# Reassignment of PSUM banks for the row-tiled attention mix, with the vector u moved to SBUF and the waits of the last groups rewritten

A Trainium2 kernel in raw Bass, reviewed for correctness before it was run.

## The reference

~~~python
import numpy as np
import jax
import jax.numpy as jnp
def _softmax(x, axis=-1):
    return jax.nn.softmax(x, axis=axis)
def _gelu(x):
    return jax.nn.gelu(x, approximate=True)
def _silu(x):
    return jax.nn.silu(x)
def _sigmoid(x):
    return jax.nn.sigmoid(x)
def _layernorm(x, axis=-1, eps=1e-05):
    m = jnp.mean(x, axis=axis, keepdims=True)
    v = jnp.var(x, axis=axis, keepdims=True)
    return (x - m) / jnp.sqrt(v + eps)
def _scatter_add(tgt, idx, src, axis=0):
    return tgt.at[idx].add(src)
def _segment_sum(src, seg, n):
    return jax.ops.segment_sum(src, seg, n)
kernel_name = 'mk_adj_resnorm_d1_adj_r2_e5d22d'
def setup_inputs(seed: int=0):
    np.random.seed(seed)
    _w = jnp.asarray
    def _rec_inputs():
        import jax
        import jax.numpy as jnp
        _gk = jax.random.key(seed)
        x = 0.0002141 + 1 * jax.random.normal(jax.random.fold_in(_gk, 1), (128, 64, 384), jnp.float32)
        _a = jax.random.bernoulli(jax.random.fold_in(_gk, 2), 0.125, (128, 64, 64))
        _a = jnp.logical_or(_a, jnp.swapaxes(_a, -1, -2))
        _a = jnp.logical_or(_a, jnp.eye(64, dtype=bool))
        adj = _a.astype(jnp.int32)
        return (x, adj)
    x, adj = _rec_inputs()
    def _L0_gnn_setup():
        import jax, jax.numpy as jnp
        import numpy as np
        B, S, HID, DEP, DS, NTYPES = (8, 128, 384, 64, 384, 45)
        NEG = -1000000000.0
        key = jax.random.key(seed)
        ks = jax.random.split(key, 10)
        sc = lambda fan_in: 1.0 / np.sqrt(fan_in)
        return {'h': jax.random.normal(ks[0], (B, S, HID), dtype=jnp.float32), 'dep_type_matrix': jax.random.randint(ks[1], (B, S, S), 0, NTYPES), 'dep_emb_table': jax.random.normal(ks[2], (NTYPES, DEP), dtype=jnp.float32), 'W1_w': jax.random.normal(ks[3], (HID + DEP, DS), dtype=jnp.float32) * sc(HID + DEP), 'W1_b': jnp.zeros((DS,), dtype=jnp.float32), 'W2_w': jax.random.normal(ks[4], (HID + DEP, DS), dtype=jnp.float32) * sc(HID + DEP), 'W2_b': jnp.zeros((DS,), dtype=jnp.float32), 'gcn_w': jax.random.normal(ks[5], (HID, HID), dtype=jnp.float32) * sc(HID), 'gcn_b': jnp.zeros((HID,), dtype=jnp.float32), 'Wo_w': jax.random.normal(ks[6], (DS, HID), dtype=jnp.float32) * sc(DS), 'Wo_b': jnp.zeros((HID,), dtype=jnp.float32)}
    _L0_gnn_all = _L0_gnn_setup()
    _L0_gnn_in = {k: v for k, v in _L0_gnn_all.items() if k in ('dep_emb_table', 'W1_w', 'W1_b', 'W2_w', 'W2_b', 'gcn_w', 'gcn_b', 'Wo_w', 'Wo_b')}
    del _L0_gnn_all
    return {'x': x, 'adj': adj, 'L0_gnn_dep_emb_table': _L0_gnn_in['dep_emb_table'], 'L0_gnn_W1_w': _L0_gnn_in['W1_w'], 'L0_gnn_W1_b': _L0_gnn_in['W1_b'], 'L0_gnn_W2_w': _L0_gnn_in['W2_w'], 'L0_gnn_W2_b': _L0_gnn_in['W2_b'], 'L0_gnn_gcn_w': _L0_gnn_in['gcn_w'], 'L0_gnn_gcn_b': _L0_gnn_in['gcn_b'], 'L0_gnn_Wo_w': _L0_gnn_in['Wo_w'], 'L0_gnn_Wo_b': _L0_gnn_in['Wo_b']}
def reference(x, adj, L0_gnn_dep_emb_table, L0_gnn_W1_w, L0_gnn_W1_b, L0_gnn_W2_w, L0_gnn_W2_b, L0_gnn_gcn_w, L0_gnn_gcn_b, L0_gnn_Wo_w, L0_gnn_Wo_b):
    import jax
    import jax.numpy as jnp
    def _L0_gnn_ref(h, dep_type_matrix, dep_emb_table, W1_w, W1_b, W2_w, W2_b, gcn_w, gcn_b, Wo_w, Wo_b):
        import jax, jax.numpy as jnp
        import numpy as np
        B, S, HID, DEP, DS, NTYPES = (8, 128, 384, 64, 384, 45)
        NEG = -1000000000.0
        adj = dep_type_matrix != 0
        dep_emb = dep_emb_table[dep_type_matrix]
        hi_t = jnp.einsum('bid,de->bie', h, W1_w[:HID])[:, :, None, :] + jnp.einsum('bijd,de->bije', dep_emb, W1_w[HID:]) + W1_b
        hj_t = jnp.einsum('bjd,de->bje', h, W2_w[:HID])[:, None, :, :] + jnp.einsum('bijd,de->bije', dep_emb, W2_w[HID:]) + W2_b
        relevance = jnp.sum(hi_t * hj_t, axis=-1)
        masked = jnp.where(adj, relevance, NEG)
        A = jax.nn.softmax(masked, axis=2)
        h_syn = h
        for _ in range(1):
            aggregated = jnp.einsum('bij,bjd->bid', A, h_syn)
            h_syn = jax.nn.relu(aggregated @ gcn_w + gcn_b)
        return h_syn @ Wo_w + Wo_b
    x = _layernorm(x + _L0_gnn_ref(x, adj, L0_gnn_dep_emb_table, L0_gnn_W1_w, L0_gnn_W1_b, L0_gnn_W2_w, L0_gnn_W2_b, L0_gnn_gcn_w, L0_gnn_gcn_b, L0_gnn_Wo_w, L0_gnn_Wo_b), axis=-1)
    return x
_drawn_inputs = setup_inputs
def setup_inputs(seed=0):
    import zlib
    import numpy as np
    out = dict(_drawn_inputs(seed))
    spreads = {'L0_gnn_W1_b': (0.0, 0.1),
     'L0_gnn_W2_b': (0.0, 0.1),
     'L0_gnn_gcn_b': (0.0, 0.1),
     'L0_gnn_Wo_b': (0.0, 0.1)}
    factors = {}
    for name, (base, spread) in spreads.items():
        noise = np.random.default_rng([zlib.crc32(name.encode()), seed]).standard_normal(out[name].shape)
        drawn = base * np.exp(spread * noise) if base else spread * noise
        out[name] = jnp.asarray(drawn.astype(out[name].dtype))
    for name, factor in factors.items():
        out[name] = (out[name] * factor).astype(out[name].dtype)
    return out
~~~

## The kernel before

This version failed with a data race:

~~~text
PsumBankConflict: PSUM bank conflict (core 0): PE WRITE(banks) and the earlier PE WRITE(banks) both use PSUM bank 6, partitions 0-31, and nothing orders them: the earlier instruction is PE instruction #135 and engine PE is only synchronized with PE instructions through #117. PSUM collision: two Tensor Engine matmuls from different row tiles (stationary operands at SBUF partitions 0 and 64, tiling mode 64x64) write the same PSUM bank quadrant (partitions 0-63 and 0-63) without ordering. The PE array runs different row tiles of one tiling mode concurrently; on trn2 this is NRT error 1004 (PSUM_COLLISION) at 4 or more fp32 columns per matmul and silently wrong sums at 1-2 columns. Order the two with a semaphore wait, or put them on different banks. (neuron-cc's scheduler fences such pairs, in a pass concourse does not run; Tile serializes the accesses to each PSUM bank.)
Prior Instruction I-444 :  PE Matmult out=[dt.float32@banks_set+3264:[[4096, 64], [1, 64]]] in=[dt.float32@at_sb_set+192:[[256, 64], [1, 64]], dt.float32@x_sb_set+1408:[[3072, 64], [1, 64]]] start_tensor_calc=True stop_tensor_calc=True tile_size=(64, 64) tile_position=(0, 0) 
Current Instruction I-462 :  PE Matmult out=[dt.float32@banks_set+3328:[[4096, 64], [1, 64]]] in=[dt.float32@at_sb_set+16384:[[256, 64], [1, 64]], dt.float32@x_sb_set+196864:[[3072, 64], [1, 64]]] start_tensor_calc=True stop_tensor_calc=True tile_size=(64, 64) tile_position=(64, 0) 
~~~

Parts that the change does not touch are left out, as marked.

~~~python
from contextlib import ExitStack
import concourse.bass as bass
from concourse import mybir
F32 = mybir.dt.float32
F32R = mybir.dt.float32r
I32 = mybir.dt.int32
ALU = mybir.AluOpType
ACT = mybir.ActivationFunctionType
AX_X = mybir.AxisListType.X
AX_XY = mybir.AxisListType.XY
P = 128
NEG = 1.0e9
EPS = 1e-5
WARM_UP = 384, 384, 384
def gnn_layernorm_kernel(nc, x, x_t, adj, adj_t, edge, biases, w1_t, w2_t, gcn_w, wo_w, wo_b, out):
    HID, TOKENS = x_t.shape
    NODES = adj.shape[2]
    EDIM, NTYPES = edge.shape[0], edge.shape[1] - 2 * HID
    C = HID // P
    PAIRS = 4
    GT = PAIRS * P
    GROUPS = TOKENS // GT
    HALVES = PAIRS // 2
    MIX = PAIRS * NODES
    LAST = GROUPS - 1
    assert 2 * NODES == P and GROUPS % 2 == 0 and GROUPS >= 4
    x_rows = x.rearrange("b n d -> (b n) d").rearrange("(g q p) d -> g p q d", q=PAIRS, p=P)
    out_rows = out.rearrange("b n d -> (b n) d").rearrange("(g q p) d -> g p q d", q=PAIRS, p=P)
    xt_cols = x_t.rearrange("(c p) (g t) -> g p c t", p=P, t=GT)
    adj_rows = adj.rearrange("(g e n) i j -> g e i n j", e=2, n=PAIRS)
    x_pair = x.rearrange("b n d -> (b n) d").rearrange("(m p) d -> m p d", p=P)
# ... lines 32 to 35 left out
    with ExitStack() as ctx:
        def sb(name, shape, dt=F32):
            return ctx.enter_context(nc.sbuf_tensor(name, shape, dt))
        def sem(name):
            return ctx.enter_context(nc.semaphore(name))
        xt_hi = sb("xt_hi", [P, 2, C, GT], F32R)
        xt_lo = sb("xt_lo", [P, 2, C, GT], F32R)
        wo_hi = sb("wo_hi", [P, C, HID], F32R)
        wo_lo = sb("wo_lo", [P, C, HID], F32R)
        z_hi = sb("z_hi", [P, C, GT], F32R)
        z_lo = sb("z_lo", [P, C, GT], F32R)
        sb("gap0", [P, 48])
        m_hi = sb("m_hi", [P, C, HID], F32R)
        m_lo = sb("m_lo", [P, C, HID], F32R)
        hs_hi = sb("hs_hi", [P, C, GT], F32R)
        hs_lo = sb("hs_lo", [P, C, GT], F32R)
        gcn_hi = sb("gcn_hi", [P, C, HID], F32R)
        gcn_lo = sb("gcn_lo", [P, C, HID], F32R)
# ... lines 54 to 58 left out
        w1e_sb, w2e_sb = edge_sb[0:EDIM, NTYPES:], edge_sb[EDIM:2 * EDIM, NTYPES:]
        bias_sb = sb("bias_sb", [P, 3 * C])
        b1_sb, b2_sb, gb_sb = (bias_sb[:, n * C:(n + 1) * C] for n in range(3))
        ngb_sb = sb("ngb_sb", [P, C])
        wob_sb = sb("wob_sb", [P, HID])
        gcn_sb = sb("gcn_sb", [P, C, HID])
        wo_sb = sb("wo_sb", [P, C, HID])
        c1_sb = sb("c1_sb", [P, C])
        c2_sb = sb("c2_sb", [P, C])
        c12_sb = sb("c12_sb", [P, C])
        r_sb = sb("r_sb", [P, C])
        k_sb = sb("k_sb", [P, 1])
        xt_sb = sb("xt_sb", [P, 2, C, GT])
        x_sb = sb("x_sb", [P, 2, PAIRS, HID])
        adj_sb = sb("adj_sb", [P, 2, PAIRS, NODES], I32)
        neg_sb = sb("neg_sb", [P, 2, PAIRS, NODES])
        gt_sb = sb("gt_sb", [P, C, GT])
        less_sb = sb("less_sb", [P, C, GT])
        xu_row = sb("xu_row", [P, PAIRS])
        srow = sb("srow", [P, PAIRS])
        rel = sb("rel", [P, PAIRS, NODES])
        nmax = sb("nmax", [P, PAIRS])
        prob = sb("prob", [P, PAIRS, NODES])
        psum_row = sb("psum_row", [P, PAIRS])
        rsum = sb("rsum", [P, PAIRS])
        attn = sb("attn", [P, C, P])
        weights = sb("weights", [P, PAIRS, NODES])
        at_sb = sb("at_sb", [P, MIX])
        hs_sb = sb("hs_sb", [P, C, P])
        y_sb = sb("y_sb", [P, 2, PAIRS, HID])
        stats = sb("stats", [P, PAIRS, 6])
        mv = sb("mv", [P, 3 * PAIRS, 2])
        veps = sb("veps", [P, 3 * PAIRS])
        mhalf = sb("mhalf", [P, 3 * PAIRS])
        eps_sb = sb("eps_sb", [P, 3 * PAIRS])
        rstd = sb("rstd", [P, 3 * PAIRS])
        nmr = sb("nmr", [P, 3 * PAIRS])
# ... lines 96 to 107 left out
        k_all = sb("k_all", [P, NTYPES])
        xu_sb = sb("xu_sb", [P, NTYPES])
        xr_sb = sb("xr_sb", [P, NTYPES])
        onehot = sb("onehot", [P, NODES, NTYPES])
        pick_u = sb("pick_u", [P, NODES])
        pick_r = sb("pick_r", [P, P])
        edges = sb("edges", [P, NODES])
        products = onehot[:].rearrange("p m t -> p (m t)")[:, 0:PAIRS * HID].rearrange("p (q d) -> p q d", d=HID)
        banks = ctx.enter_context(nc.psum_tensor("banks", [P, 8, 512], F32))
        bank = [banks[:, i, :] for i in range(8)]
        score = bank[0]
        GEMM_BANK = [bank[2], bank[3], bank[1]]
        PROJ_BANK = bank[4:7]
        PROJ1_BANK = bank[1:4]
        M_BANK = bank[4:7]
        U_BANK = bank[7]
        C_BANK = bank[1], bank[2]
        WARM_BANK = bank[3]
        MIX_BANK = ((4, 4, 6), (5, 5, 6))
        BLOCKS = 0, 2, 1
        K_AT = C * NODES
        edge_loaded = [sem(f"edge_loaded{i}") for i in range(2)]
        emb_ready = sem("emb_ready")
        bias_loaded = sem("bias_loaded")
        w12_loaded = [sem(f"w12_loaded{c}") for c in range(C)]
        gcn_loaded = sem("gcn_loaded")
        wob_loaded = sem("wob_loaded")
        wo_loaded = sem("wo_loaded")
        xt0_loaded = sem("xt0_loaded")
        xt_loaded = [sem(f"xt_loaded{i}") for i in range(2)]
        x_loaded = [sem(f"x_loaded{i}") for i in range(2)]
        y_loaded = [sem(f"y_loaded{i}") for i in range(2)]
        adj_loaded = [sem(f"adj_loaded{i}") for i in range(2)]
        stored = [sem(f"stored{i}") for i in range(2)]
        max_zero = sem("max_zero")
        adjmax = sem("adjmax")
        rowmax_ready = sem("rowmax_ready")
# ... lines 145 to 149 left out
        warm_zero = sem("warm_zero")
        attn_zero = sem("attn_zero")
        ones_ready = sem("ones_ready")
        c_mm = sem("c_mm")
        ngb_ready = sem("ngb_ready")
        c12_sb_ready = sem("c12_sb_ready")
        c2_ready = sem("c2_ready")
        c1_ready = sem("c1_ready")
        xt0_hi = sem("xt0_hi")
        xt0_lo = sem("xt0_lo")
        m_mm = sem("m_mm")
        m_hi_ready = sem("m_hi_ready")
        m_lo_ready = sem("m_lo_ready")
        rk_mm = sem("rk_mm")
        rk_ready = sem("rk_ready")
        gcn_hi_ready = sem("gcn_hi_ready")
        gcn_lo_ready = sem("gcn_lo_ready")
        u_mm = sem("u_mm")
        wo_hi_ready = sem("wo_hi_ready")
        wo_lo_ready = sem("wo_lo_ready")
        xhi = sem("xhi")
        xlo = sem("xlo")
        negm = sem("negm")
        xb = sem("xb")
        proj_mm = sem("proj_mm")
        gt_ready = sem("gt_ready")
        score_mm = sem("score_mm")
        gemm_mm = sem("gemm_mm")
        xu_ready = sem("xu_ready")
        srow_ready = sem("srow_ready")
        masked = sem("masked")
        expd = sem("expd")
        normed = sem("normed")
        turn_mm = sem("turn_mm")
        at_ready = sem("at_ready")
        mix_begun = sem("mix_begun")
        mix_mm = sem("mix_mm")
# ... lines 187 to 189 left out
        less_ready = sem("less_ready")
        hslo = sem("hslo")
        out_mm = sem("out_mm")
        added = sem("added")
        statd = sem("statd")
        aggrd = sem("aggrd")
# ... lines 196 to 218 left out
        pair_turn_mm = sem("pair_turn_mm")
        pair_at_ready = sem("pair_at_ready")
        pair_mix_mm = sem("pair_mix_mm")
        pair_hs_ready = sem("pair_hs_ready")
        pair_out_mm = sem("pair_out_mm")
        pair_y = sem("pair_y")
        pair_aggr = sem("pair_aggr")
        pair_veps = sem("pair_veps")
        pair_rstd = sem("pair_rstd")
        pair_y_ready = sem("pair_y_ready")
        pair_stored = sem("pair_stored")
        def is_general(eng):
            eng.wait_ge(general_ready, 1)
            return eng.value_load(general[0:1, 0:1], min_val=0, max_val=1) > 0
        def f32(ap):
            return ap.bitcast(F32)
        def out_bank(g, q):
            if static(g, LAST - 2) and HALVES <= q:
                return bank[7]
            if static(g, LAST - 1):
                return bank[(7, 1, 5, 6)[q]]
            if static(g, LAST):
                return bank[(7, 1, 2, 3)[q]]
            return bank[(1, 2, 3, 1)[q]]
        def gemm_bank(g):
            return bank[2:5] if static(g, LAST) else GEMM_BANK
        def column(g, q):
            return q + PAIRS * max(g - (LAST - 2), 0) if isinstance(g, int) else q
        def y_home(g, slot):
            if static(g, LAST):
                return xt_sb[:, 0].rearrange("p c t -> p (c t)").rearrange("p (q d) -> p q d", d=HID)
            return y_sb[:, slot]
        def hs_home(g):
            return (xt_hi[:, 0], xt_lo[:, 0]) if static(g, LAST - 1) else (hs_hi, hs_lo)
        def mixed(f):
            if f == C - 1:
                halves = bank[MIX_BANK[0][f]][:, 0:GT].rearrange("p (h t) -> p h t", h=2)
            else:
                halves = banks[:, MIX_BANK[0][f]:MIX_BANK[1][f] + 1, MIX * f:MIX * (f + 1)]
            return halves.rearrange("p h (q n) -> p h q n", n=NODES)
        def mix_at(f, h):
            return MIX * (h if f == C - 1 else f)
        def by_graph(row):
            return row.rearrange("p (q h n) -> p h q n", h=2, n=NODES)
        def run(eng, body):
            body(0, 0)
            body(1, 1)
            with eng.Fori(0, (GROUPS - 4) // 2) as i:
                body(2 * i + 2, 0)
                body(2 * i + 3, 1)
            body(LAST - 1, 0)
            body(LAST, 1)
        def static(g, n):
            return isinstance(g, int) and g == n
        def before(g, n):
            return not isinstance(g, int) or g < n
        def half(g, slot):
            return g // 2 if isinstance(g, int) else (g - slot) // 2
        STORES = [HALVES * (GROUPS // 2), HALVES * (GROUPS // 2 - 1) + PAIRS]
        block = ctx.enter_context(nc.Block())
        @block.sync
        def _(sp):
# ... lines 281 to 286 left out
            for c in range(C):
                sp.dma_start(w2t_sb[:, c, 0:HID], w2_t[c * P:(c + 1) * P]).then_inc(w12_loaded[c], 16)
            sp.dma_start(xt_sb[:, 0, :, 0:GT // 2], xt_cols[0][:, :, 0:GT // 2]).then_inc(xt0_loaded, 16)
            sp.dma_start(xt_sb[:, 0, :, GT // 2:GT], xt_cols[0][:, :, GT // 2:GT]).then_inc(xt_loaded[0], 16)
            sp.dma_start(x_sb[:, 0], x_rows[0]).then_inc(x_loaded[0], 16)
            load_adj(0, 0)
            sp.dma_start(xt_sb[:, 1], xt_cols[1]).then_inc(xt_loaded[1], 16)
            sp.dma_start(gcn_sb[:], gcn_w.rearrange("(c p) n -> p c n", p=P)).then_inc(gcn_loaded, 16)
            sp.dma_start(x_sb[:, 1], x_rows[1]).then_inc(x_loaded[1], 16)
            sp.dma_start(wo_sb[:], wo_w.rearrange("(c p) n -> p c n", p=P)).then_inc(wo_loaded, 16)
            load_adj(1, 1)
# ... lines 298 to 300 left out
            def body(g, par):
                if not static(g, 0) and before(g, LAST):
                    sp.wait_ge(mix_mm, g)
                    sp.dma_start(x_sb[:, 1 - par], x_rows[g + 1]).then_inc(x_loaded[1 - par], 16)
                if before(g, GROUPS - 2):
                    sp.wait_ge(score_mm, g + 1)
                    sp.wait_ge(xlo, g + 1)
# ... lines 308 to 310 left out
                    load_adj(g + 2, par)
                elif static(g, LAST - 1):
                    sp.wait_ge(score_mm, g + 1)
                    sp.wait_ge(xlo, g + 1)
                    sp.dma_start(y_home(LAST, 1), x_rows[LAST]).then_inc(y_loaded[1], 16)
                if static(g, 0) or static(g, 1):
                    return
                if static(g, LAST):
                    for h in range(HALVES):
                        sp.wait_ge(y_end, h + 1)
                        sp.dma_start(out_rows[g - 2][:, 2 * h:2 * h + 2], y_sb[:, par, 2 * h:2 * h + 2]).then_inc(stored[par], 16)
                    for h in range(HALVES):
                        sp.wait_ge(y_end, h + 3)
                        sp.dma_start(out_rows[g - 1][:, 2 * h:2 * h + 2], y_sb[:, 1 - par, 2 * h:2 * h + 2]).then_inc(stored[1 - par], 16)
                    return
                for h in range(HALVES):
                    sp.wait_ge(y_ready, HALVES * (g - 2) + h + 1)
                    sp.dma_start(out_rows[g - 2][:, 2 * h:2 * h + 2], y_sb[:, par, 2 * h:2 * h + 2]).then_inc(stored[par], 16)
                sp.wait_ge(stored[par], 1 + 16 * HALVES * half(g, par))
                sp.dma_start(y_sb[:, par], x_rows[g]).then_inc(y_loaded[par], 16)
            run(sp, body)
            for q in range(PAIRS):
                if q < HALVES:
                    sp.wait_ge(y_end, q + 5)
                else:
                    sp.wait_ge(y_ready, HALVES * (LAST - 2) + q - 1)
                sp.dma_start(out_rows[LAST][:, q], y_home(LAST, 1)[:, q]).then_inc(stored[1], 16)
            again = is_general(sp)
            for slot in range(2):
                sp.wait_ge(stored[slot], 1 + 16 * STORES[slot])
            with sp.If(again):
                sp.sem_inc(pair_stored, 1)
                with sp.Fori(0, TOKENS // P) as n:
                    sp.wait_ge(pair_stored, 1 + 16 * n)
                    sp.dma_start(xt_sb[:, 0, :, 0:P], xt_pair[n]).then_inc(pair_xt_loaded, 16)
                    sp.dma_start(x_sb[:, 0, 0, :], x_pair[n]).then_inc(pair_x_loaded, 16)
                    sp.dma_start(adj_sb[:, 0, 0, :], adj_pair[n]).then_inc(pair_adj_loaded, 16)
                    sp.dma_start(adj_sb[:, 1, 0, :], adjt_pair[n]).then_inc(pair_adj_loaded, 16)
# ... lines 349 to 352 left out
        def _(pe):
# ... lines 354 to 357 left out
            def proj(g, par, into=PROJ_BANK, parts=range(C * C)):
                for part in parts:
                    f, c = part // C, part % C
                    fs = slice(f * P, (f + 1) * P)
                    mm = three(into[f][:, 0:GT], m_hi[:, c, fs], m_lo[:, c, fs],
                               xt_hi[:, par, c, :], xt_lo[:, par, c, :], c == 0, c == C - 1)
                    if c == C - 1:
                        mm.then_inc(proj_mm, 1)
            def score_stage(g, par):
                pe.wait_ge(gt_ready, C * (g + 1))
                for n in range(PAIRS):
                    for c in range(C):
                        for e in range(2):
                            q, h = HALVES * e + n // 2, n % 2
                            ts = slice(q * P + h * NODES, q * P + (h + 1) * NODES)
                            mm = pe.matmul(score[e * NODES:(e + 1) * NODES, n * NODES:(n + 1) * NODES],
                                           gt_sb[:, c, ts], xt_sb[:, par, c, ts], start=(c == 0), stop=(c == C - 1))
                mm.then_inc(score_mm, 1)
            def gemm(g):
                for f in range(C):
                    fs = slice(f * P, (f + 1) * P)
                    if not (static(g, 0) or static(g, LAST)):
                        pe.wait_ge(added, PAIRS * (g - 1) + f + 2)
                    for n, c in enumerate(BLOCKS):
                        if f == 0:
                            pe.wait_ge(zlo, C * g + n + 1)
                        mm = three(gemm_bank(g)[f][:, 0:GT], gcn_hi[:, c, fs], gcn_lo[:, c, fs],
                                   z_hi[:, c, :], z_lo[:, c, :], n == 0, n == C - 1)
                    mm.then_inc(gemm_mm, 1)
            def turned(q):
                at = q % HALVES * P + q // HALVES * NODES
                return slice(at, at + NODES)
            def turn(g):
                pe.wait_ge(normed, 2 * (g + 1))
                for v in range(HALVES):
                    mm = pe.transpose(score[:, v * P:(v + 1) * P],
                                      weights[:, 2 * v:2 * v + 2, :].rearrange("p h n -> p (h n)"), ident[:])
                mm.then_inc(turn_mm, 1)
            def mix(g, par):
                pe.wait_ge(at_ready, g + 1)
                if static(g, 0):
                    pe.wait_ge(gt_ready, C)
                elif not static(g, LAST):
                    pe.wait_ge(gt_ready, C * (g + 2))
                pe.sem_inc(mix_begun, 1)
                def pass_of(*streams):
                    for q in range(PAIRS):
                        for f, h in streams:
                            at = mix_at(f, h)
                            rows = slice(h * NODES, (h + 1) * NODES)
                            for e in range(2):
                                mm = pe.matmul(
                                    bank[MIX_BANK[h][f]][e * NODES:(e + 1) * NODES, at + q * NODES:at + (q + 1) * NODES],
                                    x_sb[rows, par, q, f * P + e * NODES:f * P + (e + 1) * NODES],
                                    at_sb[rows, turned(q)], start=True, stop=True)
                    return mm
                pass_of((0, 1), (2, 0))
                pass_of((1, 1), (0, 0))
                pass_of((2, 1), (1, 0)).then_inc(mix_mm, 1)
            def out(g, q):
                if static(g, LAST):
                    pe.wait_ge(hslo, C * GROUPS)
                    pe.wait_ge(added, PAIRS * (g - 1) + (1, 2, 2, 2)[q])
                elif static(g, LAST - 1):
                    pe.wait_ge(hslo, C * (g + 1))
                    pe.wait_ge(added, PAIRS * g)
                elif q == PAIRS - 1:
                    pe.wait_ge(added, PAIRS * g + (3 if static(g, LAST - 2) else 1))
                else:
                    pe.wait_ge(hslo, C * (g + 1))
                ts = slice(q * P, (q + 1) * P)
                high, low = hs_home(g)
                for n, c in enumerate(BLOCKS):
                    mm = three(out_bank(g, q)[:, 0:HID], high[:, c, ts], low[:, c, ts], wo_hi[:, c, :], wo_lo[:, c, :],
                               n == 0, n == C - 1)
                mm.then_inc(out_mm, 1)
            def warm(n):
                pe.matmul(WARM_BANK[:, 0:n], zero[:].to_broadcast([P, P]), zero[:].to_broadcast([P, n]),
                          start=True, stop=True)
            pe.wait_ge(warm_zero, 1)
            for n in WARM_UP:
                warm(n)
            def m_stage(c):
                pe.wait_ge(w12_loaded[c], 32)
                for d in range(C):
                    mm = pe.matmul(M_BANK[d][:, 0:HID], w1t_sb[:, c, d * P:(d + 1) * P], w2t_sb[:, c, :],
                                   start=(c == 0), stop=(c == C - 1))
                    if c == C - 1:
                        mm.then_inc(m_mm, 1)
            def r_stage(d):
                for c in range(C):
                    for e in range(2):
                        at = d * P + e * NODES
                        pe.matmul(score[e * NODES:(e + 1) * NODES, d * NODES:(d + 1) * NODES],
                                  w2t_sb[:, c, at:at + NODES], c1_sb[:, c:c + 1].to_broadcast([P, NODES]),
                                  start=(c == 0), stop=(c == C - 1))
            m_stage(0)
# ... lines 455 to 465 left out
            for c in range(C):
                mm = pe.matmul(U_BANK[:, 0:HID], c2_sb[:, c:c + 1].to_broadcast([P, P]), w1t_sb[:, c, :],
                               start=(c == 0), stop=(c == C - 1))
            mm.then_inc(u_mm, 1)
# ... lines 470 to 482 left out
            def body(g, par):
                if not static(g, 0):
                    mix(g - 1, 1 - par)
                score_stage(g, par)
# ... lines 487 to 492 left out
                if static(g, 1):
                    pe.wait_ge(gcn_lo_ready, 1)
                elif static(g, LAST):
                    out(g - 2, 2)
                else:
                    out(g - 2, 3)
                gemm(g - 1)
# ... lines 500 to 518 left out
            pe.wait_ge(rowmax_ready, 1)
            pe.wait_ge(at_ready, GROUPS)
            pe.transpose(score[0:1, 0:P], row_max[:], ident[:]).then_inc(rowmax_mm, 1)
            with pe.If(is_general(pe)):
# ... lines 523 to 573 left out
        def _(act):
# ... lines 575 to 603 left out
            for c in range(C):
                act.copy(xt_hi[:, 0, c, 0:GT // 2], xt_sb[:, 0, c, 0:GT // 2]).then_inc(xt0_hi, 1)
            act.wait_ge(xt_loaded[0], 16)
            act.copy(xt_hi[:, 0, :, GT // 2:GT], xt_sb[:, 0, :, GT // 2:GT]).then_inc(xhi, 1)
            for d in range(C):
                act.wait_ge(m_mm, d + 1)
# ... lines 610 to 630 left out
            def hidden(g):
                if static(g, 0):
                    act.wait_ge(ngb_ready, 1)
                else:
                    act.wait_ge(hslo, C * g)
                for f in range(C):
                    act.wait_ge(gemm_mm, C * g + f + 1)
                    act.activation(hs_home(g)[0][:, f, :], gemm_bank(g)[f][:, 0:GT], ACT.Relu,
                                   bias=gb_sb[:, f:f + 1]).then_inc(hshi, 1)
                    act.wait_ge(hshi, C * g + f + 1)
                    act.activation(less_sb[:, f, :], f32(hs_home(g)[0][:, f, :]), ACT.Identity,
                                   bias=ngb_sb[:, f:f + 1]).then_inc(less_ready, 1)
            def body(g, par):
                if not static(g, 0):
                    split_z(g - 1)
                weigh(g)
                if before(g, LAST - 1):
                    split_x(g + 2, par)
                if not static(g, 0):
                    hidden(g - 1)
                act.wait_ge(turn_mm, g + 1)
                act.copy(at_sb[:], score[:, 0:MIX]).then_inc(at_ready, 1)
                if before(g, LAST):
                    project_out(g + 1, PROJ1_BANK if static(g, 0) else PROJ_BANK)
                    row_terms(g + 1)
                else:
                    split_z(g)
                    normalise_last(LAST - 2, 1, 1, (0, 1))
# ... lines 659 to 662 left out
            normalise_last(LAST - 1, 0, 3, (2, 3))
            for q in range(HALVES):
                normalise_last(LAST, 1, q + 4, (q,))
            with act.If(is_general(act)):
                with act.Fori(0, TOKENS // P) as n:
                    act.wait_ge(pair_rel, 5 * (n + 1))
                    act.activation(prob[:, 0, :], rel[:, 0, :], ACT.Exp, bias=nmax[:, 0:1],
                                   accum_out=psum_row[:, 0:1]).then_inc(pair_exp, 1)
                    act.wait_ge(pair_turn_mm, n + 1)
                    act.copy(at_sb[:, 0:P], score[:, P:2 * P]).then_inc(pair_at_ready, 1)
                    act.wait_ge(pair_mix_mm, n + 1)
                    for f in range(C):
                        a = act.activation(hs_sb[:, f, 0:P], bank[5][:, f * P:(f + 1) * P], ACT.Relu,
                                           bias=gb_sb[:, f:f + 1])
                    a.then_inc(pair_hs_ready, 1)
        @block.vector
        def _(dve):
            def row_products(g, slot):
                dve.wait_ge(x_loaded[slot], 16 * (half(g, slot) + 1))
                if not static(g, 0):
                    dve.wait_ge(srow_ready, g)
                for q in range(PAIRS):
                    a = dve.scalar_tensor_tensor(products[:, q, :], x_sb[:, slot, q, :], 1.0, U_BANK[:, 0:HID], ALU.mult, ALU.mult,
                                                 accum_out=xu_row[:, q:q + 1])
                a.then_inc(xu_ready, 1)
            def add_x(g, slot, q):
                if q == 0:
                    dve.wait_ge(xb, g + 1)
                dve.wait_ge(out_mm, PAIRS * g + q + 1)
                dve.tensor_tensor(y_home(g, slot)[:, q, :], out_bank(g, q)[:, 0:HID], y_home(g, slot)[:, q, :],
                                  ALU.add).then_inc(added, 1)
            def statistics(g, slot, q):
                dve.wait_ge(added, PAIRS * g + q + 1)
                dve.bn_stats(stats[:, q, :], y_home(g, slot)[:, q, :]).then_inc(statd, 1)
            def residual(g, slot, q):
                add_x(g, slot, q)
                statistics(g, slot, q)
            def moments(g, pairs):
                for q in pairs:
                    a = dve.bn_aggr(mv[:, column(g, q), :], stats[:, q, :])
                a.then_inc(aggrd, 1)
            def normalise(g, slot, n, pairs):
                dve.wait_ge(rstd_ready, n)
                for q in pairs:
                    at = column(g, q)
                    a = dve.tensor_scalar(y_home(g, slot)[:, q, :], y_home(g, slot)[:, q, :], mv[:, at, 0:1], rstd[:, at:at + 1],
                                          ALU.subtract, ALU.mult)
                a.then_inc(y_ready, 1)
            dve.memset(zero[:], 0.0).then_inc(warm_zero, 1)
# ... lines 712 to 716 left out
            dve.wait_ge(bias_loaded, 16)
            dve.tensor_scalar(ngb_sb[:], gb_sb, -1.0, None, ALU.mult).then_inc(ngb_ready, 1)
            dve.wait_ge(c_mm, 1)
            dve.tensor_tensor(c2_sb[:], C_BANK[1][:, 0:C * NODES:NODES], b2_sb, ALU.add).then_inc(c2_ready, 1)
            dve.tensor_tensor(c1_sb[:], C_BANK[0][:, 0:C * NODES:NODES], b1_sb, ALU.add).then_inc(c1_ready, 1)
            dve.wait_ge(c2_ready, 1)
            dve.wait_ge(c1_ready, 1)
            dve.tensor_tensor(c12_sb[:], c1_sb[:], c2_sb[:], ALU.mult).then_inc(c12_sb_ready, 1)
            for c in range(C):
                dve.wait_ge(xt0_hi, c + 1)
                dve.tensor_tensor(xt_lo[:, 0, c, 0:GT // 2], xt_sb[:, 0, c, 0:GT // 2],
                                  f32(xt_hi[:, 0, c, 0:GT // 2]), ALU.subtract).then_inc(xt0_lo, 1)
            for d in range(C):
                dve.wait_ge(m_hi_ready, d + 1)
                dve.tensor_tensor(m_lo[:, d, :], M_BANK[d][:, 0:HID], f32(m_hi[:, d, :]),
                                  ALU.subtract).then_inc(m_lo_ready, 1)
            dve.wait_ge(rk_mm, 1)
            dve.tensor_copy(r_sb[:], score[:, 0:K_AT:NODES]).then_inc(rk_ready, 1)
            dve.tensor_reduce(k_sb[:], score[:, K_AT:K_AT + C], AX_X, ALU.add).then_inc(rk_ready, 1)
            dve.wait_ge(u_mm, 1)
            row_products(0, 0)
            dve.wait_ge(gcn_hi_ready, 1)
            dve.tensor_tensor(gcn_lo[:], gcn_sb[:], f32(gcn_hi[:]), ALU.subtract).then_inc(gcn_lo_ready, 1)
            def most(slot):
                dve.tensor_tensor(adj_max[:], adj_max[:], adj_sb[:, slot], ALU.max).then_inc(adjmax, 1)
            def low_z(g):
                for n, f in enumerate(BLOCKS):
                    dve.wait_ge(zhi, C * g + n + 1)
                    for h in range(HALVES):
                        a = dve.tensor_tensor(by_graph(z_lo[:, f, :])[:, h], mixed(f)[:, h],
                                              by_graph(f32(z_hi[:, f, :]))[:, h], ALU.subtract)
                    a.then_inc(zlo, 1)
            def low_hidden(g, f):
                dve.wait_ge(less_ready, C * g + f + 1)
                dve.scalar_tensor_tensor(hs_home(g)[1][:, f, :], gemm_bank(g)[f][:, 0:GT], ngb_sb[:, f:f + 1],
                                         less_sb[:, f, :], ALU.max, ALU.subtract).then_inc(hslo, 1)
            def body(g, par):
                if not static(g, 0):
                    low_z(g - 1)
                dve.wait_ge(score_mm, g + 1)
                dve.wait_ge(negm, g + 1)
                dve.wait_ge(srow_ready, g + 1)
                for q in range(PAIRS):
                    a = dve.scalar_tensor_tensor(rel[:, q, :], score[:, q * NODES:(q + 1) * NODES],
                                                 srow[:, q:q + 1], adj_sb[:, par, q, :], ALU.add, ALU.mult)
                a.then_inc(masked, 1)
                dve.wait_ge(masked, 3 * g + 1)
# ... lines 764 to 766 left out
                if static(g, LAST):
                    residual(g - 2, par, 2)
                elif not (static(g, 0) or static(g, 1)):
                    residual(g - 2, par, 3)
                    dve.wait_ge(statd, PAIRS * (g - 1))
                if static(g, 0):
                    dve.wait_ge(max_zero, 1)
                else:
                    dve.wait_ge(adjmax, g)
                most(par)
                if not (static(g, 0) or static(g, 1) or static(g, LAST)):
                    moments(g - 2, range(PAIRS))
                dve.wait_ge(expd, g + 1)
                dve.reciprocal(rsum[:], psum_row[:]).then_inc(normed, 1)
                dve.wait_ge(normed, 2 * g + 1)
                dve.tensor_tensor(weights[:], prob[:], rsum[:].rearrange("p (q o) -> p q o", o=1)
                                  .to_broadcast([P, PAIRS, NODES]), ALU.mult).then_inc(normed, 1)
                if static(g, LAST):
                    dve.wait_ge(adjmax, GROUPS)
                    dve.tensor_reduce(row_max[:], adj_max[:], AX_XY, ALU.max).then_inc(rowmax_ready, 1)
                elif not (static(g, 0) or static(g, 1)):
                    for h in range(HALVES):
                        normalise(g - 2, par, g - 1, (2 * h, 2 * h + 1))
                if not static(g, 0):
                    for f in range(C):
                        low_hidden(g - 1, f)
                if before(g, LAST):
                    row_products(g + 1, 1 - par)
                    if not static(g, 0):
                        for q in range(2 if static(g, LAST - 1) else PAIRS - 1):
                            residual(g - 1, 1 - par, q)
                    return
# ... lines 799 to 823 left out
            with dve.If(is_general(dve)):
# ... lines 825 to 832 left out
                dve.wait_ge(c_all_ready, 1)
                dve.tensor_tensor(c12_all[:], c1_all[:], c2_all[:], ALU.mult).then_inc(c12_ready, 1)
                dve.wait_ge(tables_mm, 1)
                for c in range(C):
# ... lines 837 to 844 left out
                with dve.Fori(0, TOKENS // P) as n:
# ... lines 846 to 852 left out
                    for side, row in ((1, xr_sb), (0, xu_sb)):
# ... lines 854 to 860 left out
                        dve.wait_ge(pair_pick, done + 1)
                        dve.tensor_tensor(onehot[:], onehot[:], spread(row[:]), ALU.mult).then_inc(pair_pick, 1)
                        dve.wait_ge(pair_pick, done + 2)
                        if side:
# ... lines 865 to 878 left out
                    dve.tensor_scalar(neg_sb[:, 0, 0, :], edges[:], NEG, -NEG, ALU.mult, ALU.add)
                    dve.tensor_tensor(rel[:, 0, :], rel[:, 0, :], edges[:], ALU.mult).then_inc(pair_rel, 1)
                    dve.wait_ge(pair_rel, 5 * n + 3)
                    dve.tensor_tensor(rel[:, 0, :], rel[:, 0, :], neg_sb[:, 0, 0, :], ALU.add).then_inc(pair_rel, 1)
# ... lines 883 to 904 left out
                    dve.tensor_scalar(y_sb[:, 0, 0, :], y_sb[:, 0, 0, :], mv[:, 0, 0:1], rstd[:, 0:1],
                                      ALU.subtract, ALU.mult).then_inc(pair_y_ready, 1)
        @block.gpsimd
        def _(pool):
# ... lines 909 to 912 left out
            def mask(g, slot):
                pool.tensor_scalar(neg_sb[:, slot], adj_sb[:, slot], NEG, -NEG, ALU.mult, ALU.add).then_inc(negm, 1)
            def bias_x(g, slot):
                pool.wait_ge(y_loaded[slot], 16 * (half(g, slot) + 1))
# ... lines 917 to 939 left out
            pool.tensor_tensor(xt_lo[:, 0, :, GT // 2:GT], xt_sb[:, 0, :, GT // 2:GT],
                               f32(xt_hi[:, 0, :, GT // 2:GT]), ALU.subtract).then_inc(xlo, 1)
            split_x(1, 1)
            pool.wait_ge(adj_loaded[0], 32)
# ... lines 944 to 977 left out
def kernel(x, adj, L0_gnn_dep_emb_table, L0_gnn_W1_w, L0_gnn_W1_b, L0_gnn_W2_w, L0_gnn_W2_b,
# ... lines 979 to 1002 left out
    for name, a in laid_out.items():
        a = np.ascontiguousarray(a)
        arrays[f"in_{name}_dram"] = a
        args.append(nc.dram_tensor(f"in_{name}_dram", a.shape, mybir.dt.from_np(a.dtype), kind="ExternalInput").ap())
    out = nc.dram_tensor("out_0_dram", x.shape, F32, kind="ExternalOutput").ap()
# ... lines 1008 to 1011 left out
~~~

## The change

The attention mix runs its two 64-row halves as separate PE row tiles. This version gives each half its own banks: 4 and 6 for the lower half, 5 and 7 for the upper. To free bank 7, the broadcast vector u is copied once into `u_row`, and `row_products` reads it from SBUF. Output products of the last three groups and GCN products of the last group change banks, and the PE waits of the last groups are restated for the new bank owners.

~~~diff
--- before.py
+++ after.py
@@ -73,8 +73,9 @@
         adj_sb = sb("adj_sb", [P, 2, PAIRS, NODES], I32)
         neg_sb = sb("neg_sb", [P, 2, PAIRS, NODES])
         gt_sb = sb("gt_sb", [P, C, GT])
         less_sb = sb("less_sb", [P, C, GT])
+        u_row = sb("u_row", [P, HID])
         xu_row = sb("xu_row", [P, PAIRS])
         srow = sb("srow", [P, PAIRS])
         rel = sb("rel", [P, PAIRS, NODES])
         nmax = sb("nmax", [P, PAIRS])
@@ -122,9 +123,9 @@
         M_BANK = bank[4:7]
         U_BANK = bank[7]
         C_BANK = bank[1], bank[2]
         WARM_BANK = bank[3]
-        MIX_BANK = ((4, 4, 6), (5, 5, 6))
+        MIX_BANK = ((4, 4, 6), (5, 5, 7))
         BLOCKS = 0, 2, 1
         K_AT = C * NODES
         edge_loaded = [sem(f"edge_loaded{i}") for i in range(2)]
         emb_ready = sem("emb_ready")
@@ -164,8 +165,9 @@
         rk_ready = sem("rk_ready")
         gcn_hi_ready = sem("gcn_hi_ready")
         gcn_lo_ready = sem("gcn_lo_ready")
         u_mm = sem("u_mm")
+        u_ready = sem("u_ready")
         wo_hi_ready = sem("wo_hi_ready")
         wo_lo_ready = sem("wo_lo_ready")
         xhi = sem("xhi")
         xlo = sem("xlo")
@@ -233,16 +235,16 @@
         def f32(ap):
             return ap.bitcast(F32)
         def out_bank(g, q):
             if static(g, LAST - 2) and HALVES <= q:
-                return bank[7]
+                return bank[(3, 2)[q - HALVES]]
             if static(g, LAST - 1):
-                return bank[(7, 1, 5, 6)[q]]
+                return bank[(3, 1, 6, 7)[q]]
             if static(g, LAST):
-                return bank[(7, 1, 2, 3)[q]]
+                return bank[(3, 1, 2, 4)[q]]
             return bank[(1, 2, 3, 1)[q]]
         def gemm_bank(g):
-            return bank[2:5] if static(g, LAST) else GEMM_BANK
+            return [bank[2], bank[4], bank[5]] if static(g, LAST) else GEMM_BANK
         def column(g, q):
             return q + PAIRS * max(g - (LAST - 2), 0) if isinstance(g, int) else q
         def y_home(g, slot):
             if static(g, LAST):
@@ -250,15 +252,11 @@
             return y_sb[:, slot]
         def hs_home(g):
             return (xt_hi[:, 0], xt_lo[:, 0]) if static(g, LAST - 1) else (hs_hi, hs_lo)
         def mixed(f):
-            if f == C - 1:
-                halves = bank[MIX_BANK[0][f]][:, 0:GT].rearrange("p (h t) -> p h t", h=2)
-            else:
-                halves = banks[:, MIX_BANK[0][f]:MIX_BANK[1][f] + 1, MIX * f:MIX * (f + 1)]
+            at, b0, b1 = MIX * (f % 2), MIX_BANK[0][f], MIX_BANK[1][f]
+            halves = banks[:, b0:b1 + 1, at:at + MIX]
             return halves.rearrange("p h (q n) -> p h q n", n=NODES)
-        def mix_at(f, h):
-            return MIX * (h if f == C - 1 else f)
         def by_graph(row):
             return row.rearrange("p (q h n) -> p h q n", h=2, n=NODES)
         def run(eng, body):
             body(0, 0)
@@ -375,9 +373,11 @@
                 mm.then_inc(score_mm, 1)
             def gemm(g):
                 for f in range(C):
                     fs = slice(f * P, (f + 1) * P)
-                    if not (static(g, 0) or static(g, LAST)):
+                    if static(g, LAST):
+                        pe.wait_ge(added, PAIRS * (g - 1))
+                    elif not (static(g, 0) or static(g, LAST - 1) and f == C - 1):
                         pe.wait_ge(added, PAIRS * (g - 1) + f + 2)
                     for n, c in enumerate(BLOCKS):
                         if f == 0:
                             pe.wait_ge(zlo, C * g + n + 1)
@@ -402,9 +402,9 @@
                 pe.sem_inc(mix_begun, 1)
                 def pass_of(*streams):
                     for q in range(PAIRS):
                         for f, h in streams:
-                            at = mix_at(f, h)
+                            at = MIX * (f % 2)
                             rows = slice(h * NODES, (h + 1) * NODES)
                             for e in range(2):
                                 mm = pe.matmul(
                                     bank[MIX_BANK[h][f]][e * NODES:(e + 1) * NODES, at + q * NODES:at + (q + 1) * NODES],
@@ -414,18 +414,16 @@
                 pass_of((0, 1), (2, 0))
                 pass_of((1, 1), (0, 0))
                 pass_of((2, 1), (1, 0)).then_inc(mix_mm, 1)
             def out(g, q):
-                if static(g, LAST):
-                    pe.wait_ge(hslo, C * GROUPS)
-                    pe.wait_ge(added, PAIRS * (g - 1) + (1, 2, 2, 2)[q])
-                elif static(g, LAST - 1):
+                if q < HALVES or static(g, LAST):
                     pe.wait_ge(hslo, C * (g + 1))
-                    pe.wait_ge(added, PAIRS * g)
-                elif q == PAIRS - 1:
-                    pe.wait_ge(added, PAIRS * g + (3 if static(g, LAST - 2) else 1))
-                else:
-                    pe.wait_ge(hslo, C * (g + 1))
+                if static(g, LAST) and q < HALVES:
+                    pe.wait_ge(added, PAIRS * (g - 1) + q + 1)
+                elif q == PAIRS - 1 and static(g, LAST - 2):
+                    pe.wait_ge(hslo, C * (g + 1) + 1)
+                elif q == PAIRS - 1 and before(g, LAST - 2):
+                    pe.wait_ge(added, PAIRS * g + 1)
                 ts = slice(q * P, (q + 1) * P)
                 high, low = hs_home(g)
                 for n, c in enumerate(BLOCKS):
                     mm = three(out_bank(g, q)[:, 0:HID], high[:, c, ts], low[:, c, ts], wo_hi[:, c, :], wo_lo[:, c, :],
@@ -681,9 +679,9 @@
                 dve.wait_ge(x_loaded[slot], 16 * (half(g, slot) + 1))
                 if not static(g, 0):
                     dve.wait_ge(srow_ready, g)
                 for q in range(PAIRS):
-                    a = dve.scalar_tensor_tensor(products[:, q, :], x_sb[:, slot, q, :], 1.0, U_BANK[:, 0:HID], ALU.mult, ALU.mult,
+                    a = dve.scalar_tensor_tensor(products[:, q, :], x_sb[:, slot, q, :], 1.0, u_row[:], ALU.mult, ALU.mult,
                                                  accum_out=xu_row[:, q:q + 1])
                 a.then_inc(xu_ready, 1)
             def add_x(g, slot, q):
                 if q == 0:
@@ -733,8 +731,10 @@
             dve.wait_ge(rk_mm, 1)
             dve.tensor_copy(r_sb[:], score[:, 0:K_AT:NODES]).then_inc(rk_ready, 1)
             dve.tensor_reduce(k_sb[:], score[:, K_AT:K_AT + C], AX_X, ALU.add).then_inc(rk_ready, 1)
             dve.wait_ge(u_mm, 1)
+            dve.tensor_copy(u_row[:], U_BANK[:, 0:HID]).then_inc(u_ready, 1)
+            dve.wait_ge(u_ready, 1)
             row_products(0, 0)
             dve.wait_ge(gcn_hi_ready, 1)
             dve.tensor_tensor(gcn_lo[:], gcn_sb[:], f32(gcn_hi[:]), ALU.subtract).then_inc(gcn_lo_ready, 1)
             def most(slot):
~~~

## The check

The check is the build for the chip, then a run in the instruction-level simulator with its race detector on. The run must end, and the outputs must be finite and agree with the reference within bounds. The ways it can end:

A. it passes
B. a data race: two accesses to the same memory (SBUF, PSUM or DRAM) that nothing orders, a PSUM bank conflict among them
C. a semaphore race: a wait that different increments can meet, or an increment or clear that is not ordered with a wait and can change what the wait sees
D. deadlock or hang: instructions wait on each other for ever, whether the build finds the cycle, the simulator stops, or the run times out
E. NaN or inf turns up in an output or on the way
F. wrong values: finite, but they differ from the reference by more than the check allows
G. a read of memory that was never written or still holds another tile's data, or an access out of bounds
H. the build refuses the kernel: no space, an operand or instruction that the hardware rules do not allow, or a check of the builder such as low-precision accumulation
I. the chip stops the program with an error

## The review, before the run

**Mix banks (the earlier failure).** `MIX_BANK = ((4, 4, 6), (5, 5, 7))` with column base `MIX * (f % 2)`.
- Pass 1 writes bank 5 (rows 64-127) and bank 6 (rows 0-63).
- Pass 2 writes banks 5 and 4. Pass 3 writes banks 7 and 4.
- Row tile 0 touches only 4 and 6; row tile 64 only 5 and 7. Blocks f=0 and f=1 share a bank at columns 0 and 256.
- `mixed(f)` slices `banks[:, b0:b1 + 1, at:at + MIX]`: banks 4-5 for f=0 and 1, banks 6-7 for f=2. This matches the writer.

**Bank 7 handover.** `u_mm` orders the u product before the copy, and `dve.wait_ge(u_ready, 1)` orders the copy before `row_products`. `mix(0)` follows `turn(0)`, which waits for `normed` 2. DVE raises that after its `u_ready` wait, so the first mix write cannot overtake the copy. Later mixes follow `gemm`, whose `zlo` waits cover both the ACT and DVE reads.

**u_row.** It adds 1536 bytes per partition. The visible tensors plus a guess for the hidden ones come to about 180 KB, which fits. Both SBUF inputs of the product start at partition 0, and the fp32 copy is exact.

**Steady state.** `out` q=0 and q=1 wait for `hslo`; q=2 inherits that through PE order; q=3 (bank 1) waits for `added >= 4g+1`. `gemm` waits for 4(g-1)+2, +3 and +4, matching banks 2, 3 and 1. Loop trips carry a non-integer g, so `before` is true for them.

**Tail, with 16 groups and LAST = 15.**
- `out(13, 2)` uses bank 3. `gemm(13)` block 1 was its last user, covered by `hslo` 42.
- `gemm(14)`: bank 2 waits for `added` 54, bank 3 for 55. Bank 1 needs only 53, so skipping the f=2 wait is safe. The old wait for 56 there formed a cycle with DVE, which runs `low_hidden(14, f)` before its residual for (13, 3). The new condition removes that cycle.
- `out(13, 3)` reuses bank 2 after `hslo` 43, the read of `gemm(14)` block 0. It must be issued after `gemm(14)`. The visible order, `out(g - 2, 2)` then `gemm(g - 1)`, supports this. DVE reaches that `low_hidden` without needing `turn(15)`, so no cycle appears.
- `out(14, 0)` and `out(14, 1)` use banks 3 and 1 after `hslo` 45.
- `gemm(15)` waits for `added` 56, which covers bank 2. Banks 4 and 5 follow all three `zlo` waits of f=0.
- `out(14, 2)` and `out(14, 3)` use banks 6 and 7 with no wait of their own. They are safe if issued after `gemm(15)`. The old banks 5 and 6 needed the same placement.
- `out(15, q)`: banks 3 and 1 wait for `added` 57 and 58; banks 2 and 4 are covered by `hslo` 48.

**ACT against DVE reads.** The Trainium skill's PSUM page counts two engines reading one bank and quadrant at once as a collision. `hidden` and `low_hidden` use distinct banks per block, including 2, 4, 5 for the last group. DVE's late residuals read banks 2, 3 and 1 while `split_z(15)` reads 4-7. Within `split_z`, blocks 0 and 1 still share banks 4-5 and block 2 stays apart. Any guard for the third block is in unseen lines that this change does not disturb.

**SBUF reuse.** `hidden(15)` rewrites `hs_hi`, read by `out(13, 3)`; `gemm_mm` from the later `gemm(15)` orders them. `hidden(14)` writes `xt_hi[:, 0]`, a separate home.

**Layouts and numerics.** `turned(q)` picks v = q%2 and e = q//2, matching the transpose output. `mixed(f)[:, h]` pairs with `by_graph` by (q, n). Each mix product is a single start/stop matmul, so clearing bits in a shared bank loses no sum.

**Semaphores.** `u_ready` has one increment and one wait. `hslo` and `added` only rise, each from DVE alone.

**Least trust.** The unseen PE and DVE tail. The previous run stopped at the first mix, so that run never exercised this order.

A 0.70, B 0.11, C 0.02, D 0.09, E 0.01, F 0.03, G 0.02, H 0.02, I 0.00

Forecast: A.

## The result

The version failed with a semaphore race.

~~~text
SemaphoreRace: Pool (I-2683) waits for semaphore $116 y_loaded1 >= 112, which can be met by SP (I-208) (incremented it to 112) and also by SP (I-215) (incremented it to 128): on hardware the wait may pass after either.
~~~

## The repair

A later version passed the same check. Against the failing version:

~~~diff
--- before.py
+++ after.py
@@ -132,18 +132,19 @@
         bias_loaded = sem("bias_loaded")
         w12_loaded = [sem(f"w12_loaded{c}") for c in range(C)]
         gcn_loaded = sem("gcn_loaded")
         wob_loaded = sem("wob_loaded")
         wo_loaded = sem("wo_loaded")
         xt0_loaded = sem("xt0_loaded")
         xt_loaded = [sem(f"xt_loaded{i}") for i in range(2)]
         x_loaded = [sem(f"x_loaded{i}") for i in range(2)]
         y_loaded = [sem(f"y_loaded{i}") for i in range(2)]
+        y_last_loaded = sem("y_last_loaded")
         adj_loaded = [sem(f"adj_loaded{i}") for i in range(2)]
         stored = [sem(f"stored{i}") for i in range(2)]
         max_zero = sem("max_zero")
         adjmax = sem("adjmax")
         rowmax_ready = sem("rowmax_ready")
         rowmax_mm = sem("rowmax_mm")
         allmax_ready = sem("allmax_ready")
         general_ready = sem("general_ready")
         ident_zero = sem("ident_zero")
@@ -304,19 +305,19 @@
                     sp.wait_ge(score_mm, g + 1)
                     sp.wait_ge(xlo, g + 1)
                     sp.dma_start(xt_sb[:, par], xt_cols[g + 2]).then_inc(xt_loaded[par], 16)
                     sp.wait_ge(masked, 3 * (g + 1))
                     sp.wait_ge(adjmax, g + 1)
                     load_adj(g + 2, par)
                 elif static(g, LAST - 1):
                     sp.wait_ge(score_mm, g + 1)
                     sp.wait_ge(xlo, g + 1)
-                    sp.dma_start(y_home(LAST, 1), x_rows[LAST]).then_inc(y_loaded[1], 16)
+                    sp.dma_start(y_home(LAST, 1), x_rows[LAST]).then_inc(y_last_loaded, 16)
                 if static(g, 0) or static(g, 1):
                     return
                 if static(g, LAST):
                     for h in range(HALVES):
                         sp.wait_ge(y_end, h + 1)
                         sp.dma_start(out_rows[g - 2][:, 2 * h:2 * h + 2], y_sb[:, par, 2 * h:2 * h + 2]).then_inc(stored[par], 16)
                     for h in range(HALVES):
                         sp.wait_ge(y_end, h + 3)
                         sp.dma_start(out_rows[g - 1][:, 2 * h:2 * h + 2], y_sb[:, 1 - par, 2 * h:2 * h + 2]).then_inc(stored[1 - par], 16)
@@ -907,19 +908,22 @@
         @block.gpsimd
         def _(pool):
             def split_x(g, slot):
                 pool.wait_ge(xhi, g + 1)
                 pool.tensor_tensor(xt_lo[:, slot], xt_sb[:, slot], f32(xt_hi[:, slot]),
                                    ALU.subtract).then_inc(xlo, 1)
             def mask(g, slot):
                 pool.tensor_scalar(neg_sb[:, slot], adj_sb[:, slot], NEG, -NEG, ALU.mult, ALU.add).then_inc(negm, 1)
             def bias_x(g, slot):
-                pool.wait_ge(y_loaded[slot], 16 * (half(g, slot) + 1))
+                if static(g, LAST):
+                    pool.wait_ge(y_last_loaded, 16)
+                else:
+                    pool.wait_ge(y_loaded[slot], 16 * (half(g, slot) + 1))
                 pool.tensor_tensor(y_home(g, slot), y_home(g, slot),
                                    wob_sb[:].rearrange("p (o n) -> p o n", o=1).to_broadcast([P, PAIRS, HID]),
                                    ALU.add).then_inc(xb, 1)
             def inverse_std(n, g, qs):
                 qs = slice(column(g, qs.start), column(g, qs.start) + qs.stop - qs.start)
                 pool.wait_ge(aggrd, n)
                 pool.tensor_tensor(veps[:, qs], mv[:, qs, 1], eps_sb[:, qs], ALU.add).then_inc(veps_ready, 1)
                 pool.wait_ge(veps_ready, n)
                 pool.tensor_tensor(rstd[:, qs], veps[:, qs], mhalf[:, qs], ALU.pow).then_inc(rstd_ready, 1)
~~~

## Which parts matter

Each of these was run through the same check:

- only the part of the repair at lines 141 to 141 (from `adj_loaded = [sem(f"adj_loaded{i}") for i in range(2)]`) of the failing version: failed with a semaphore race, as before
- the repair without its part at lines 313 to 313 (from `sp.dma_start(y_home(LAST, 1), x_rows[LAST]).then_inc(y_loaded[1], 16)`) of the failing version: failed with a semaphore race, as before
- the repair without its part at lines 916 to 916 (from `pool.wait_ge(y_loaded[slot], 16 * (half(g, slot) + 1))`) of the failing version: deadlocked ("DeadlockException: Deadlock detected! / simulate(): machine quiescent with 30 timeline(s) still parked — deadlock: /   core 0 I-1438: parked on SemWait { wait: SyncWait { sync_type: semaphore, id: 172, ant_name: Some("hslo"), wait_mode: sem_ge_imm, wait_value: Some(48), wait_reg: None }, receive_overhead_ns: 12 }")

## Why

**The fault.** Two loads share one semaphore, and nothing makes the second wait until Pool has consumed the count of the first. The lines lie in the SP and Pool programs:

- `sp.dma_start(y_sb[:, par], x_rows[g]).then_inc(y_loaded[par], 16)`
- `sp.dma_start(y_home(LAST, 1), x_rows[LAST]).then_inc(y_loaded[1], 16)`
- `pool.wait_ge(y_loaded[slot], 16 * (half(g, slot) + 1))`

**The count.** TOKENS is 8192 and GT is 512, so GROUPS is 16 and LAST is 15. SP's loop covers g = 2 to 13. In slot 1 the loads at g = 3, 5, 7, 9, 11 and 13 give six increments. One earlier load of group 1, which must lie in lines left out, makes seven, or 112. In body 14, SP loads group 15 and raises the same semaphore to 128.

Pool's wait for 112 has half = 6, so in slot 1 it belongs to group 13. Its wait for group 15 is 128. The wait for 112 can therefore be met by the load of group 13 or by that of group 15, as the message says.

**Why only this pair.** An ordinary load of group g follows the stores of group g-2. Those wait for `y_ready`, which follows `normalise`, then `add_x`, then `xb`, then Pool's wait for group g-2. So the previous wait on the slot has passed before the next load is issued.

The load of group 15 goes to a separate home in `xt_sb` and skips that chain. Before it, body 14 on SP waits for `mix_mm` 14, `score_mm` 15 and `xlo` 15. On the visible lines, `mix(13)` and `score_stage(14)` need no `xb` of group 13: DVE, up to the weights of group 13, has added no group past 11. `xlo` 15 comes from Pool's split of group 14. Pool's order of that split against `bias_x(13)` is left out, but the message shows that it does not close the gap.

**Relation to the change.** No SP or Pool line was changed. The three lines above stand in the earlier version too, which stopped at the bank conflict. That it carried the same race is read from the code, not run.

**The repair.** It creates `y_last_loaded`, raises it from the load of group 15, and makes `bias_x(LAST)` wait for 16 on it.

- The declaration alone fails as before.
- Without the SP part the race remains, because `y_loaded[1]` still reaches 128.
- Without the Pool part the check deadlocks. Group 15's wait for 128 has only 112 to meet it.

The two moves must come together, with the declaration they use. This is a cure: `y_loaded[1]` ends at 112, so only the load of group 13 can meet that wait. The bank table, `u_row`, and the PE waits on `hslo` and `added` are not touched by the repair.

**Not settled.** The deadlock message shows a parked wait for `hslo` 48. Among visible lines that is PE's wait in `out(LAST, q)`, after `gemm(LAST)` if the review's order holds. The raise is `low_hidden(15, 2)` on DVE, whose place in the tail is left out. How Pool's stop reaches it is therefore not shown.

## On a chip

Yes, it can do harm. The Trainium skill's page "DMA: Bandwidth & Descriptors" says that two DMAs in flight on one semaphore can pass a wait early, because the later one's engine completions fill the count, and reports stale partitions seen on trn2. Here `bias_x(13)` could then add the bias to parts of `y_sb` slot 1 not yet loaded; no visible wait of SP between the two loads requires that the load of group 13 has landed.

## The review in hindsight

The review gave C a chance of 0.02 on the step "`u_ready` has one increment and one wait. `hslo` and `added` only rise, each from DVE alone." Those statements hold, but they cover only three semaphores of the changed lines, and no step of the review counts `y_loaded`. It had itself noted that "The previous run stopped at the first mix, so that run never exercised this order", yet applied that only to the PE and DVE tail.

The unchanged semaphores had not been exercised past that point either. Both the load of group LAST that raises `y_loaded[1]` and Pool's wait `16 * (half(g, slot) + 1)` were printed. Counting slot 1 gives waits of 112 for group 13 and 128 for group 15, and the special load skips the store chain that orders every other pair. Its visible guards are `mix_mm`, `score_mm` and `xlo`, none of which visibly needs `bias_x(13)`. Pool's body order was left out, so the doubt could not have become certainty, but it deserved far more than 0.02.

The bank, `u_row` and tail work met no contradiction in this run, and the repair that passed leaves those lines alone.

## What to carry to other kernels

When a failure that stopped a run early is removed, recheck the semaphores of the whole kernel, including code the change leaves alone, because the earlier run says nothing about what lay behind it. For each DMA semaphore shared by successive loads that are waited for one by one, find the chain that makes load n+1 wait until load n has landed, for example because the consumer has passed its wait for load n. Look hardest at a special-case load in the last trip that goes to a different buffer, since it may skip that chain. Give such a load its own semaphore, and move the increment and the wait together: moving only the increment deadlocked here.
